# A change to a kernel

A Trainium2 kernel in raw Bass for eight cores. Each change is traced through the code before it is run; then its result is given, and at the end why.

## The inputs

From the reference program:

~~~python
kernel_name = 'mk_decoder_preln_d1_seqx_r4_27d2e2'
~~~

The reference program's inputs, by name, type and shape, before any split over the cores:

~~~text
x: float32 [16, 256, 256]
ctx_1024: float32 [16, 256, 256]
mask_1x1xSxS2_ik0: int32 [1, 1, 256, 256]
L0_attn_Wq: float32 [256, 256]
L0_attn_Wk: float32 [256, 256]
L0_attn_Wv: float32 [256, 256]
L0_xattn_wq: float32 [256, 256]
L0_xattn_wk: float32 [256, 256]
L0_xattn_wv: float32 [256, 256]
L0_xattn_wo: float32 [256, 256]
L0_ffn_w1: float32 [8, 256, 128]
L0_ffn_b1: float32 [8, 128]
L0_ffn_w2: float32 [8, 128, 256]
L0_ffn_b2: float32 [8, 256]
L0_ffn_centroids: float32 [8, 256]
L0_ffn_w_route: float32 [8, 256]
~~~

## The kernel

This version passes the check below. Parts that the changes do not touch are left out, as marked.

~~~python
from contextlib import ExitStack
import concourse.bass as bass
from concourse import mybir
ALU = mybir.AluOpType
ACT = mybir.ActivationFunctionType
AX_X = mybir.AxisListType.X
F32 = mybir.dt.float32
F32R = mybir.dt.float32r
BF16 = mybir.dt.bfloat16
I32 = mybir.dt.int32
NCORES = 8
BATCHES = 16
NB = BATCHES // NCORES
P = 128
S = 256
T = S // P
D = 256
C = D // P
# ... lines 19 to 24 left out
MASKED = -float(2 ** 32)
# ... lines 26 to 35 left out
NGROUPS = NB * H // GROUP
NPROBS = 8
GROWS = 96
HEADS = NB * H
# ... lines 40 to 54 stand in the diff
MAX_STEP = {GROUP * g + GROUP: g for g in range(NGROUPS)}
PV_STEP = {GROUP * g + GROUP - 1 + LAG + PV_LAG: g for g in range(NGROUPS)}
AHEAD = {40: 1, 41: 1}
AFTER = [("hidden0", 0), ("hidden1", 0), ("natural0", 1), ("natural1", 1), ("hidden2", 0), ("gatesT", 0),
# ... lines 59 to 66 left out
NBANKS = 7
CROSS_BANKS = (4, 5, 6)
def place_work():
    bank, turn, uses = {}, {}, [0] * NBANKS
    def put(item, k):
        bank[item] = k
        uses[k] += 1
        turn[item] = uses[k]
    for item in BEFORE:
        if item[0] not in WARM:
            put(item, BEFORE_BANK[item])
    before = list(uses)
# ... lines 79 to 87 left out
    for name, b in AFTER:
        if (name, b) == FREED:
            held = []
        for piece in {"sum0": ["out0", "out1"], "sum1": [], "sum2": [], "rest2": [], "rest3": []}.get(name, [name]):
            k = next(j % NBANKS for j in range(k + 1, k + 1 + NBANKS) if j % NBANKS not in held)
            put((piece, b), k)
        if name == "sum0":
# ... lines 95 to 102 stand in the diff
    if value > 0:
        engine.wait_ge(semaphore, value)
def decoder_layer(nc, x, ctxT_in, mask, Wq, Wk, weights, w1, b1, w2, b2, cent, routes,
                  c_ident, c_onehot, c_cos, c_sin, out):
    with ExitStack() as stack:
        def sb(name, shape, dt=F32):
            return stack.enter_context(nc.sbuf_tensor(name, shape, dt))
# ... lines 110 to 113 left out
        def sem(name):
            return stack.enter_context(nc.semaphore(name))
# ... lines 116 to 119 left out
        ident = sb("ident", [P, P])
        ident_b = sb("ident_b", [P, P], BF16)
        cos_k = sb("cos_k", [P, S])
        sin_k = sb("sin_k", [P, S])
        cos_q = sb("cos_q", [P, S])
        sin_q = sb("sin_q", [P, S])
        onehot = sb("onehot", [GROWS, E, P], F32R)
        wqk = parts("wqk", [P, C, D])
# ... lines 128 to 131 left out
        minus = sb("minus", [H, S], F32R)
# ... lines 133 to 135 left out
        cwT = parts("cwT", [P, C, 2 * E])
        cent_s = sb("cent_s", [E, D])
        cent_sq = sb("cent_sq", [E, D])
        cent_n = sb("cent_n", [E, 8])
# ... lines 140 to 146 stand in the diff
        three_c = sb("three_c", [P, 4])
        sixteenth_c = sb("sixteenth_c", [P, T])
        power_c = sb("power_c", [P, 4])
        xr = sb("xr", [P, NB, T, D])
# ... lines 151 to 159 left out
        first = [parts(f"first{b}", [P, C, S]) for b in range(NB)]
        second = [parts(f"second{b}", [P, C, S]) for b in range(NB)]
        third = [parts(f"third{b}", [P, C, S]) for b in range(NB)]
        xT = x2T = first
# ... lines 164 to 170 stand in the diff
        ctxT = parts("ctxT", [P, C, NB * S])
        rope = [sb(f"rope{j}", [P, 2, 2 * S], F32R) for j in range(2)]
        kstack = sb("kstack", [P, H, S], F32R)
        qstack = sb("qstack", [P, NB, H, S], F32R)
        vals = [sb(f"vals{b}", [P, T, H, VW]) for b in range(NB)]
        maxima = sb("maxima", [P, NB, T, H])
        mrow = sb("mrow", [GROUP, 2, S], F32R)
        probs = sb("probs", [P, NPROBS, T, S])
        att = sb("att", [P, GROUP, S])
        att_rec = sb("att_rec", [P, NB, T, H])
        logits_s = sb("logits_s", [P, NB, S])
# ... lines 182 to 190 left out
        gatesT = [sb(f"gatesT{b}", [GROWS, S], F32R) for b in range(NB)]
        w2s = [qstack[:, 0, 8 * k:8 * k + 8, :] for k in range(2)]
        gated = [[t[:, 8 * k:8 * k + 8, :] for k in range(2)] for t in (kstack[:], qstack[:, 1])]
        hidden = [probs[:, 4 * b:4 * b + 4].rearrange("p a t s -> p (a t) s") for b in range(NB)]
        raw_qk = [probs[:, 0], probs[:, 1]]
        raw_mask = probs[:, 2].bitcast(I32)
# ... lines 197 to 200 left out
        loaded = {name: sem(f"{name}_loaded") for name in const_names}
        raw_loaded = [sem("raw_Wq_loaded"), sem("raw_Wk_loaded")]
        weight_loaded = [sem(f"weight{i}_loaded") for i in range(5)]
# ... lines 204 to 212 left out
        ident_rounded = sem("ident_rounded")
        mask_made = sem("mask_made")
        alive_spread = sem("alive_spread")
# ... lines 216 to 219 left out
        weights_split = [sem(f"weight{i}_split") for i in range(5)]
# ... lines 221 to 230 left out
        work_ready = [sem(f"bank{k}_ready") for k in range(NBANKS)]
# ... lines 232 to 236 left out
        ln_newton = sem("ln_newton")
        ln_centred = sem("ln_centred")
        xn_ready = [sem(f"xn{b}_ready") for b in range(NB)]
        cosn_ready = sem("cosn_ready")
# ... lines 241 to 250 stand in the diff
        q_mixed = sem("q_mixed")
        q_summed = sem("q_summed")
        q_rounded = sem("q_rounded")
        q_split = sem("q_split")
# ... lines 255 to 275 left out
        def W(name, b):
            return work_ps[BANK[name, b]]
        def begin(pe, name, b):
            wait(pe, work_copied[BANK[name, b]], TURN[name, b] - 1)
        def ready(engine, name, b):
# ... lines 281 to 296 stand in the diff
            if b == 0:
                places = [probs[:, k].rearrange("p t s -> p (t s)") for k in range(2)]
                return [place.bitcast(F32R) for place in places], (places[1], places[0])
            places = [rope[0][:, k] for k in range(2)]
            return places, (places[1].bitcast(F32), places[0].bitcast(F32))
        block = stack.enter_context(nc.Block())
        @block.sync
        def _(sp):
# ... lines 305 to 310 left out
            sp.dma_start(ident[:], c_ident).then_inc(loaded["ident"], 16)
# ... lines 312 to 316 left out
            sp.dma_start(raw_mask, mask.rearrange("a b (t p) k -> p (a b t) k", p=P)).then_inc(loaded["mask"], 16)
            sp.dma_start(cos_k[:], c_cos).then_inc(loaded["cos"], 16)
            sp.dma_start(sin_k[:], c_sin).then_inc(loaded["sin"], 16)
            load_weight(WQ)
            load_weight(WV)
            sp.dma_start(cent_s[:], cent).then_inc(loaded["cent"], 16)
            sp.wait_ge(minus_set, 1)
            sp.wait_ge(stacks_zeroed, 1)
            for b in range(NB):
                row = STACK_AT[b] + QROWS
                sp.dma_start(kstack[row:row + 1].bitcast(F32), minus[:].bitcast(F32)).then_inc(loaded["minus"], 16)
            sp.dma_start(raw_routes[:], routes).then_inc(loaded["routes"], 16)
            sp.dma_start(b1T[:], b1).then_inc(loaded["b1"], 16)
# ... lines 330 to 339 left out
            sp.dma_start(raw_onehot, c_onehot.rearrange("r (e p) -> r e p", e=E)).then_inc(loaded["onehot"], 16)
# ... lines 341 to 378 left out
        def _(pool):
# ... lines 380 to 393 left out
            def inverse_norm(b):
# ... lines 395 to 397 left out
                def then(ins):
                    done[0] += 1
                    ins.then_inc(cosn_ready, 1)
                    pool.wait_ge(cosn_ready, done[0])
                then(g.tensor_tensor(plain, value, power_c[:, 0:2], ALU.pow))
                g.tensor_tensor(nw[:, n, 0, 2:4], plain, half_c[:, 0:2], ALU.mult)
                then(g.tensor_tensor(nw[:, n, 1, 2:4], plain, plain, ALU.mult))
                then(g.tensor_tensor(nw[:, n, 2, 2:4], nw[:, n, 1, 2:4], value, ALU.mult))
                then(g.tensor_tensor(nw[:, n, 1, 2:4], three_c[:, 0:2], nw[:, n, 2, 2:4], ALU.subtract))
                then(g.tensor_tensor(exact, nw[:, n, 1, 2:4], nw[:, n, 0, 2:4], ALU.mult))
                pool.wait_ge(ln_newton, 3 * n + 3)
# ... lines 409 to 414 stand in the diff
                pool.wait_ge(weights_rounded, nth)
                low_part(wT[1][:, i], raw_weight[i], wT[0][:, i]).then_inc(weights_split[i], 1)
            def split_context(c):
                pool.wait_ge(ctx_rounded, c + 1)
                low_part(ctxT[1][:, c], raw_ctx[:, c], ctxT[0][:, c]).then_inc(ctx_split, 1)
            def mix_keys(b, c):
                pool.wait_ge(k_paired[b], c + 1)
                pool.wait_ge(loaded["sin"], 16)
                pairs = keys_raw(c)[1][:, b * S:(b + 1) * S]
                g.tensor_tensor(pairs, pairs, sin_k[:], ALU.mult).then_inc(k_mixed[b], 1)
            def sum_keys(b, c):
                turned, pairs = (t[:, b * S:(b + 1) * S] for t in keys_raw(c))
# ... lines 427 to 429 left out
                else:
                    copied(pool, "keys", c)
                g.tensor_tensor(turned, turned, pairs, ALU.add).then_inc(k_summed[b], 1)
            def split_keys(b, c):
# ... lines 434 to 443 stand in the diff
                for c in range(C):
                    k = slice(c * S, (c + 1) * S)
                    pool.wait_ge(q_paired, c + 1)
                    g.tensor_tensor(pairs[:, k], pairs[:, k], sin_q[:], ALU.mult).then_inc(q_mixed, 1)
                    pool.wait_ge(q_mixed, C + c + 1)
                    if c == C - 1:
                        copied(pool, "queries", b)
                    else:
                        pool.wait_ge(q_turned_first, 1)
                    g.tensor_tensor(turned[:, k], turned[:, k], pairs[:, k], ALU.add).then_inc(q_summed, 1)
                    pool.wait_ge(q_rounded, C * b + c + 1)
                    low_part(lo[:, k], turned[:, k], hi[:, k]).then_inc(q_split, 1)
            def split_experts(i):
                pool.wait_ge(experts_rounded, i + 1)
                hi, lo = experts_parts(i)
                low_part(lo, raw_experts[:], hi).then_inc(experts_split, 1)
            def low_gated(b, i):
                pool.wait_ge(gated_rounded, 4 * b + i + 1)
                k = slice(2 * i, 2 * i + 2)
                low_part(gated[b][1][:, k], hidden[b][:, k], gated[b][0][:, k]).then_inc(gated_split[b][i], 1)
            def centroid_norms():
# ... lines 465 to 468 left out
                g.tensor_tensor(cent_n[:, 3:4], cent_n[:, 2:3], cent_n[:, 2:3], ALU.mult).then_inc(cent_newton, 1)
                pool.wait_ge(cent_newton, 2)
                g.tensor_tensor(cent_n[:, 4:5], cent_n[:, 3:4], v, ALU.mult).then_inc(cent_newton, 1)
                pool.wait_ge(cent_newton, 3)
                g.tensor_scalar(cent_n[:, 5:6], cent_n[:, 4:5], -0.5, 1.5, ALU.mult, ALU.add).then_inc(cent_newton, 1)
# ... lines 474 to 479 stand in the diff
            root(0, 1)
# ... lines 481 to 503 stand in the diff
            split_keys(1, 0)
            sum_keys(1, 1)
            root(1, 1)
            split_keys(1, 1)
            split_weight(WO, 5)
# ... lines 509 to 511 left out
            turn_queries(1)
            pool.wait_ge(b2_rounded, 1)
            pool.wait_ge(q_split, NB * C)
            low_part(b2s[64:GROWS], b2raw[64:GROWS], b2s[64:GROWS]).then_inc(b2_split, 1)
# ... lines 516 to 520 left out
            low_part(cwT[1][:], raw_routes[:], cwT[0][:]).then_inc(routes_split, 1)
# ... lines 522 to 532 left out
        def _(act):
# ... lines 534 to 536 left out
            def round_weight(i):
                act.wait_ge(weight_loaded[i], 16)
                a.copy(wT[0][:, i], raw_weight[i]).then_inc(weights_rounded, 1)
            def round_context(c):
                act.wait_ge(ctx_loaded[c], 16)
                a.copy(ctxT[0][:, c], raw_ctx[:, c]).then_inc(ctx_rounded, 1)
            def round_experts(i):
                act.wait_ge(experts_loaded[i], 16)
                a.copy(experts_parts(i)[0], raw_experts[:]).then_inc(experts_rounded, 1)
            def round_out(name, b):
# ... lines 547 to 554 stand in the diff
                a.copy(rope[c][:, 0, k], keys_raw(c)[0][:, k]).then_inc(k_rounded[b], 1)
            def centre(l, b):
                n = NB * l + b
                act.wait_ge(ln_var, n + 1)
                for t in range(T):
                    last = a.activation(rows[b][:, t], xr[:, b, t], ACT.Identity, bias=neg_mean[:, n, t:t + 1])
                last.then_inc(ln_centred, 1)
            def scale_rows(l, b):
                n = NB * l + b
                act.wait_ge(ln_centred, l + 1)
                act.wait_ge(ln_newton, 3 * n + 3)
                for t in range(T):
                    last = a.activation(rows[b][:, t], rows[b][:, t], ACT.Copy, scale=rstd[:, n, t:t + 1])
                last.then_inc(xn_ready[b], 1)
            def round_queries(b, c):
# ... lines 570 to 576 stand in the diff
                taken(a.copy(vals[b][:, :, :, 0:DK], W("values", b)[:].rearrange("p t (h d) -> p t h d", h=H)),
                      "values", b)
            def spread_alive():
# ... lines 580 to 591 stand in the diff
                taken(a.copy(maskT[:], W("maskT", 0)[:]), "maskT", 0)
            def self_softmax(b):
                act.wait_ge(self_bias_ready, b + 1)
                for t in range(T):
                    last = a.activation(rows[b][:, t], W("selfS", b)[:, t], ACT.Exp, bias=self_bias[:, b, t:t + 1],
                                        accum_out=self_sum[:, b, t:t + 1])
                taken(last, "selfS", b)
            def softmax(i):
# ... lines 600 to 604 left out
                a.activation(probs[:, i % NPROBS], scoresT_ps[i % 2][:], ACT.Exp, scale=INV_SQRT_DK).then_inc(
                    probs_ready, 1)
            def round_maxima(g):
                ready(act, "max", g)
                wait(act, mrow_loaded[g % 2], 16 * (g // 2))
                taken(a.copy(mrow[:, g % 2], W("max", g)[0:GROUP, 0, :]), "max", g)
            def copy_attention(k):
                act.wait_ge(pv_done, 2 * k + 2)
                half = k % 2
                if half == 0 and k:
                    copied(act, "natural1", 0)
                a.copy(att[:, 2 * half:2 * half + 2, :], pv_ps[:]).then_inc(att_copied, 1)
            def scaled_logits(b):
# ... lines 618 to 620 left out
                taken(a.activation(logits_s[0:2 * E, b], W("logits", b)[0:2 * E, 0, :], ACT.Copy,
                                   scale=logit_scale[:]), "logits", b)
# ... lines 623 to 625 left out
            def gates_out(b):
                ready(act, "gatesT", b)
                a.copy(gatesT[b][:], W("gatesT", b)[0:GROWS, 0, :]).then_inc(gatesT_rounded, 1)
            def expert_rows(b, i):
                name = f"hidden{i}"
                ready(act, name, b)
                for k in range(2):
                    e = 2 * i + k
                    last = a.activation(hidden[b][:, e], W(name, b)[:, k], ACT.Gelu, bias=b1T[:, e:e + 1])
                taken(last, name, b)
            def round_gated(b, i):
                copied(act, f"gate{i}", b)
                a.copy(gated[b][0][:, 2 * i:2 * i + 2], hidden[b][:, 2 * i:2 * i + 2]).then_inc(gated_rounded, 1)
            act.wait_ge(work_ready[BANK["wqk", 0]], TURN["wqk", 0])
            a.activation(wqk[0][:], W("wqk", 0)[:], ACT.Copy, scale=INV_SQRT_D).then_inc(wqk_rounded, 1)
            round_out("xT", 0)
            round_weight(WV_SELF)
            round_weight(WK)
            round_out("selfY", 0)
# ... lines 645 to 664 stand in the diff
            round_out("selfV", 1)
            round_out("selfPT", 1)
            copy_values(0)
            for c in range(C):
                round_keys(1, c)
            round_weight(WO)
            act.wait_ge(loaded["routes"], 16)
            a.copy(cwT[0][:], raw_routes[:]).then_inc(routes_rounded, 1)
            def round_constants():
                act.wait_ge(b2_loaded, 48)
                a.copy(b2s[:], b2raw[:]).then_inc(b2_rounded, 1)
                act.wait_ge(loaded["b1"], 16)
                act.wait_ge(loaded["onehot"], 16)
                a.copy(onehot[:], raw_onehot).then_inc(onehot_rounded, 1)
            round_constants()
            centre(1, 1)
            during = {2: [lambda: copy_values(1)], 3: [lambda: scale_rows(1, 1)], 4: [lambda: round_out("x2T", 1)],
                      6: [lambda: round_experts(0)],
                      8: [lambda: round_queries(1, 0)], 11: [lambda: round_queries(1, 1)],
                      20: [lambda: round_experts(1)], 28: [lambda: round_out("attT", 0)],
                      36: [lambda: round_out("x3T", 0)], 37: [lambda: scaled_logits(0)],
# ... lines 686 to 722 left out
        def _(dve):
# ... lines 724 to 726 left out
            def moments(l, b):
# ... lines 728 to 746 left out
                if l < 2 and b == 1:
                    v.tensor_scalar(neg_mean[:, n, 0:2], mv[:, n, 0:2, 0], -1.0, None, ALU.mult)
                v.tensor_scalar(var[:, n, 0:2], mv[:, n, 0:2, 1], EPS, None, ALU.add).then_inc(ln_var, 1)
                v.tensor_scalar(nw[:, n, 0, 0:2], mv[:, n, 0:2, 1], EPS, -0.5, ALU.add, ALU.mult).then_inc(
                    ln_newton, 1)
            def normalise(l, b):
# ... lines 753 to 756 left out
                for t in range(T):
                    last = v.tensor_scalar(nw[:, n, 1, t:t + 1], nw[:, n, 0, t:t + 1], guess[t], guess[t], ALU.mult,
                                           ALU.mult)
                last.then_inc(ln_newton, 1)
                dve.wait_ge(ln_newton, 3 * n + 2)
                for t in range(T):
                    last = v.tensor_scalar(rstd[:, n, t:t + 1], nw[:, n, 1, t:t + 1], 1.5, guess[t], ALU.add, ALU.mult)
# ... lines 764 to 767 left out
                for t in range(T):
                    last = v.tensor_scalar(rows[b][:, t], xr[:, b, t], mv[:, n, t, 0:1], rstd[:, n, t:t + 1],
                                           ALU.subtract, ALU.mult)
                last.then_inc(xn_ready[b], 1)
            def split_out(name, b):
# ... lines 773 to 791 stand in the diff
                    self_bias_ready, 1)
            def add_self_attention(b):
                copied(dve, "selfS", b)
                v.reciprocal(self_rec[:, b], self_sum[:, b]).then_inc(self_rec_ready, 1)
                dve.wait_ge(self_rec_ready, b + 1)
                ready(dve, "selfO", b)
                for t in range(T):
                    last = v.scalar_tensor_tensor(xr[:, b, t], W("selfO", b)[:, t], self_rec[:, b, t:t + 1],
                                                  xr[:, b, t], ALU.mult, ALU.add)
                taken(last, "selfO", b)
            def turn_keys(b, c):
                k = slice(b * S, (b + 1) * S)
                turned, pairs = (t[:, k] for t in keys_raw(c))
                ready(dve, "keys", c)
                dve.wait_ge(loaded["cos"], 16)
                v.stream_shuffle(pairs, W("keys", c)[:, b], PAIRS).then_inc(k_paired[b], 1)
                ins = v.tensor_tensor(turned, W("keys", c)[:, b], cos_k[:], ALU.mult)
                if b == 0:
# ... lines 810 to 833 stand in the diff
                for k in range(NB):
                    dve.wait_ge(k_stacked[C * k], 48)
                turned, pairs = queries_parts(b)[1]
                for c in range(C):
                    k = slice(c * S, (c + 1) * S)
                    v.stream_shuffle(pairs[:, k], W("queries", b)[:, c], PAIRS).then_inc(q_paired, 1)
                    ins = v.tensor_tensor(turned[:, k], W("queries", b)[:, c], cos_q[:], ALU.mult)
                    if c == C - 1:
                        taken(ins, "queries", b)
                    else:
                        ins.then_inc(q_turned_first, 1)
            def head_max(i):
# ... lines 846 to 850 left out
                for t in range(T):
                    ps = scores_ps[i % 2][:, t]
                    last = v.tensor_tensor_reduce(ps, ps, maskN[:, t], 1.0, LOWEST, ALU.add, ALU.max,
                                                  maxima[:, b, t, h:h + 1])
                last.then_inc(max_found, 1)
            def normalise_attention(b, t):
                name = f"natural{t}"
                ready(dve, name, b)
                heads = W(name, b)[:].rearrange("p a (g w) -> p (a g) w", w=VW)
# ... lines 860 to 901 left out
            def gates_low_part(b):
                dve.wait_ge(gatesT_rounded, b + 1)
                taken(v.tensor_tensor(gatesT[b][32:32 + E], W("gatesT", b)[32:32 + E, 0, :],
                                      gatesT[b][32:32 + E].bitcast(F32), ALU.subtract), "gatesT", b)
            def apply_gate(b, i):
                name = f"gate{i}"
                copied(dve, f"hidden{i}", b)
                ready(dve, name, b)
                k = slice(2 * i, 2 * i + 2)
                taken(v.tensor_tensor(hidden[b][:, k], hidden[b][:, k], W(name, b)[:], ALU.mult), name, b)
# ... lines 912 to 914 left out
            def low_gated(b, i):
                dve.wait_ge(gated_rounded, 4 * b + i + 1)
                k = slice(2 * i, 2 * i + 2)
                v.tensor_tensor(gated[b][1][:, k], hidden[b][:, k], gated[b][0][:, k].bitcast(F32),
                                ALU.subtract).then_inc(gated_split[b][i], 1)
            def add_experts(b, t):
                name = f"out{t}"
                ready(dve, name, b)
                taken(v.tensor_tensor(xr[:, b, t], xr[:, b, t], W(name, b)[:, 0], ALU.add), name, b)
            moments(0, 0)
            normalise(0, 0)
            dve.wait_ge(wqk_rounded, 1)
            taken(v.scalar_tensor_tensor(wqk[1][:], W("wqk", 0)[:], INV_SQRT_D, wqk[0][:].bitcast(F32), ALU.mult,
                                         ALU.subtract), "wqk", 0)
            split_out("xT", 0)
# ... lines 930 to 952 stand in the diff
            turn_keys(1, 1)
            split_out("selfPT", 1)
            def centroid_squares():
                dve.wait_ge(loaded["cent"], 16)
                carry(5)
                v.tensor_tensor_reduce(cent_sq[:], cent_s[:], cent_s[:], 1.0, 0.0, ALU.mult, ALU.add,
# ... lines 959 to 961 left out
            during = {0: [lambda: add_self_attention(1)], 1: [lambda: moments(1, 1)], 2: [lambda: normalise(1, 1)],
                      5: [lambda: split_out("x2T", 1)], 7: [lambda: pair_queries(1)], 18: [centroid_squares],
                      27: [lambda: normalise_attention(0, 0), lambda: normalise_attention(0, 1)],
                      29: [lambda: split_out("attT", 0)], 31: [lambda: add_attention(0), lambda: moments(2, 0)],
                      33: [lambda: normalise(2, 0), lambda: round_experts(2)], 36: [lambda: split_out("x3T", 0)],
# ... lines 967 to 1001 left out
        def _(pe):
            t_ = nc.tensor
            def transposed(dst, src):
                for c in range(C):
                    for t in range(T):
                        last = t_.transpose(dst[:, c, t * P:(t + 1) * P], src[:, t, c * P:(c + 1) * P], ident[:])
                return last
            def accumulate(dst, factors):
# ... lines 1010 to 1012 left out
                for i, (left, right) in enumerate(terms):
                    last = t_.matmul(dst, left, right, start=i == 0, stop=i == len(terms) - 1)
                return last
            def product(dst, left, right, late=1, low_ready=None, other_ready=None):
                other, low = ((0, 1), (1, 0)) if late == 0 else ((1, 0), (0, 1))
                for ready_, (l, r) in ((None, (0, 0)), (other_ready, other), (low_ready, low)):
                    if ready_:
                        ready_()
                    for m in range(2):
                        for c in range(C):
                            last = t_.matmul(dst[:, m], left[l][:, c, m * P:(m + 1) * P], right[r][:, c, :],
# ... lines 1024 to 1029 stand in the diff
            def of_batch(b):
                return [t[:, :, b * S:(b + 1) * S] for t in ctxT]
            def make_wqk(ps):
                for w in raw_loaded:
                    pe.wait_ge(w, 16)
                for m in range(2):
                    for c in range(C):
                        last = t_.matmul(ps[:, m], raw_qk[0][:, c, m * P:(m + 1) * P], raw_qk[1][:, c, :],
                                         start=c == 0, stop=c == C - 1)
                return last
            def keep_warm(n):
                for _ in range(n):
# ... lines 1042 to 1048 stand in the diff
                    last = make_wqk(ps)
                elif name in ("xT", "x2T", "x3T"):
                    pe.wait_ge(xn_ready[b], ("xT", "x2T", "x3T").index(name) + 1)
                    pe.wait_ge(loaded["ident"], 16)
                    last = transposed(ps, rows[b])
# ... lines 1054 to 1065 stand in the diff
                elif name == "selfO":
                    copied(pe, "selfV", b)
                    pe.wait_ge(rounded["selfPT"], b + 1)
                    last = product(ps, selfPT[b], selfV[b], 0, lambda: copied(pe, "selfPT", b))
                elif name == "keys":
                    pe.wait_ge(ctx_split, C)
                    wk = weight(WK)
                    last = accumulate(ps[:].rearrange("p b t -> p (b t)"),
                                      [([w[:, c, b * P:(b + 1) * P] for w in wk], [x_[:, c, :] for x_ in ctxT])
# ... lines 1075 to 1080 stand in the diff
                elif name == "alive":
                    pe.wait_ge(alive_spread, T)
                    for t in range(T):
                        last = t_.matmul(ps[:, 0, t * P:(t + 1) * P], alive_b[:, t], ident[:], start=True, stop=True)
                elif name == "maskT":
                    pe.wait_ge(mask_ready, T)
                    last = transposed(ps, maskN[:])
                elif name == "max":
                    pe.wait_ge(max_found, GROUP * b + GROUP)
                    batch, h = divmod(GROUP * b, H)
                    for t in range(T):
                        last = t_.transpose(ps[0:GROUP, 0, t * P:(t + 1) * P], maxima[:, batch, t, h:h + GROUP], ident[:])
                elif name.startswith("natural"):
                    t = int(name[7])
                    pe.wait_ge(att_copied, 2 * b + 2)
                    flat = ps[:].rearrange("p a b -> p (a b)")
                    for g in range(GROUP):
                        last = t_.transpose(flat[:, g * P:(g + 1) * P], att[:, g, t * P:(t + 1) * P], ident[:])
                elif name == "attT":
                    for t in range(T):
                        copied(pe, f"natural{t}", b)
                    last = transposed(ps, rows[b])
                elif name == "wo":
                    pe.wait_ge(rounded["attT"], b + 1)
                    last = product(ps, attT[b], weight(WO), 0, lambda: copied(pe, "attT", b))
                elif name == "logits":
                    pe.wait_ge(rounded["x3T"], b + 1)
# ... lines 1108 to 1135 left out
                if halves[-1] == 1:
                    last.then_inc(work_ready[BANK[name, b]], 1)
            def sum_experts(b, products):
# ... lines 1139 to 1149 left out
                for e, part, t in pieces:
# ... lines 1151 to 1158 left out
                    if (e, part) == SUMS[-1]:
                        last.then_inc(work_ready[BANK[f"out{t}", b]], 1)
# ... lines 1161 to 1173 left out
            def scoresT(i):
# ... lines 1175 to 1178 left out
                if i == 0:
                    pe.wait_ge(loaded["minus"], 16 * NB)
                    copied(pe, "maskT", 0)
                    pe.wait_ge(ident_rounded, 1)
# ... lines 1183 to 1185 left out
                for t in range(T):
                    t_.matmul(scoresT_ps[i % 2][:, t], kstack[0:STACK_END[b], h, t * P:(t + 1) * P],
                              qstack[0:STACK_END[b], b, h, :],
                              start=True, stop=False)
                    last = t_.matmul(scoresT_ps[i % 2][:, t], ident_b[:], maskT[:, t], start=False, stop=True)
                last.then_inc(scoresT_ready, 1)
            def attend(g):
# ... lines 1193 to 1196 left out
                if g % (H // GROUP) == 0:
                    copied(pe, "values", b)
                for t in range(T):
                    for j in range(GROUP):
                        last = t_.matmul(pv_ps[VW * j:VW * j + VW, g % 2], vals[b][:, t, h0 + j, :],
                                         probs[:, (GROUP * g + j) % NPROBS, t], start=t == 0, stop=t == T - 1)
                last.then_inc(pv_done, 1)
# ... lines 1204 to 1209 stand in the diff
                if step < HEADS:
                    scores(step)
                if step < len(RAMP_WARM):
                    keep_warm(RAMP_WARM[step])
# ... lines 1214 to 1223 left out
            for name, b in AFTER[sum(AHEAD.values()):]:
                if name.startswith("sum"):
                    sum_experts(b, SUMMED[name])
                elif name.startswith("rest"):
                    work(f"hidden{name[4]}", b, (1,))
                elif (name, b) in HALVED:
# ... lines 1230 to 1232 left out
def shape_constants():
    import numpy as np
    ident = np.eye(P, dtype=np.float32)
# ... lines 1236 to 1245 left out
def kernel(x, ctx_1024, mask_1x1xSxS2_ik0, L0_attn_Wq, L0_attn_Wk, L0_attn_Wv, L0_xattn_wq, L0_xattn_wk, L0_xattn_wv,
# ... lines 1247 to 1251 left out
    def turned(w):
# ... lines 1253 to 1255 left out
    whole = {
# ... lines 1257 to 1269 left out
    whole = {name: np.ascontiguousarray(a) for name, a in whole.items()}
    per_core = []
    for core in range(NCORES):
# ... lines 1273 to 1286 left out
~~~

## The check

Each version is built for the chip and then run in the instruction-level simulator with its race detector on. The run must end, and the outputs must be finite and agree with the reference within bounds. A version can fail by a data race, a semaphore race, a deadlock, NaN or inf, wrong values, a read of memory that it has not written, or a refusal by the build. The simulator fills memory that was never written with NaN and refuses most reads of bytes that still belong to an earlier tile. The race detector takes semaphore waits and drains, with what follows from them, as order. Queue order serves between TensorE's matmuls and transposes, except in the row-tile case below; on another engine it does not order a compute instruction's write after an earlier compute instruction's read, whatever the distance. It also counts as data races, when nothing orders them, two engines on one PSUM bank and 32-partition quadrant, reads included; two matmuls from different row tiles of one tiling mode into one bank and quadrant; and two Pool instructions in which different Q7 cores both read or both write the same 16 partitions, the cores being counted from each operand's start partition. A wait on an engine's compute instruction covers its earlier compute instructions. Most reads of SBUF or PSUM bytes last written under another tensor's name are refused, padding included.

## Change 1, to the kernel above

~~~diff
--- before.py
+++ after.py
@@ -40,15 +40,16 @@
 LAG = 8
 PV_LAG = 2
 STEPS = HEADS + LAG + PV_LAG
-WARM = {"warm0": 10, "warm1": 2, "warm2": 2, "warm3": 3}
+WARM = {"warm0": 21, "warm1": 2, "warm2": 1, "warm3": 3}
 RAMP_WARM = [0, 2, 2, 2, 2, 2, 2, 2, 1, 2, 1, 1]
 BEFORE = [("warm0", 0), ("wqk", 0), ("xT", 0), ("selfY", 0), ("warm1", 0), ("selfS", 0), ("selfV", 0), ("selfPT", 0),
-          ("warm2", 0), ("selfO", 0), ("xT", 1), ("keys", 0), ("keys", 1), ("alive", 0), ("x2T", 0), ("selfY", 1),
-          ("queries", 0), ("maskT", 0), ("selfS", 1), ("selfV", 1), ("values", 0), ("warm3", 0), ("selfPT", 1)]
+          ("xT", 1), ("warm2", 0), ("selfO", 0), ("keys", 0), ("keys", 1), ("selfY", 1), ("alive", 0), ("x2T", 0),
+          ("queries", 0), ("second_queries", 0), ("maskT", 0), ("selfS", 1), ("selfV", 1), ("values", 0), ("warm3", 0),
+          ("selfPT", 1)]
 BEFORE_BANK = {("wqk", 0): 0, ("xT", 0): 1, ("selfY", 0): 2, ("selfS", 0): 3, ("selfV", 0): 4, ("selfPT", 0): 6,
-               ("selfO", 0): 0, ("xT", 1): 5, ("keys", 0): 1, ("keys", 1): 2, ("alive", 0): 4, ("x2T", 0): 3,
-               ("selfY", 1): 5, ("queries", 0): 0, ("maskT", 0): 6, ("selfS", 1): 3, ("selfV", 1): 4,
-               ("values", 0): 5, ("selfPT", 1): 6}
+               ("xT", 1): 5, ("selfO", 0): 0, ("keys", 0): 1, ("keys", 1): 2, ("selfY", 1): 3, ("alive", 0): 4,
+               ("x2T", 0): 5, ("queries", 0): 0, ("second_queries", 0): 6, ("maskT", 0): 4, ("selfS", 1): 3,
+               ("selfV", 1): 5, ("values", 0): 4, ("selfPT", 1): 6}
 DURING = {0: [("selfO", 1)], 2: [("values", 1)], 4: [("x2T", 1)], 7: [("queries", 1)],
           27: [("natural0", 0), ("natural1", 0)], 28: [("attT", 0)], 31: [("wo", 0)], 36: [("x3T", 0)],
           37: [("logits", 0)], 39: [("logitsT", 0)]}
@@ -95,8 +96,8 @@
             held = [bank["out0", b], bank["out1", b]]
     return bank, turn, before
 BANK, TURN, USES_BEFORE = place_work()
-BY_POOL = ("xT", "selfY")
 SPLIT = ("xT", "selfY", "selfV", "selfPT", "x2T", "attT", "x3T")
+FIRST_QUERIES = ("queries", "second_queries")
 WV_SELF, WQ, WK, WV, WO = range(5)
 PAIRS = [i ^ HC for i in range(32)]
 def wait(engine, semaphore, value):
@@ -140,7 +141,7 @@
         logit_scale = sb("logit_scale", [2 * E, 1])
         maskN = sb("maskN", [P, T, S])
         maskT = sb("maskT", [P, T, S], BF16)
-        minus_alive = sb("minus_alive", [P, T])
+        dead = sb("dead", [P, T])
         alive_b = sb("alive_b", [P, T, P])
         carrier = sb("carrier", [P, 8])
         half_c = sb("half_c", [P, 4])
@@ -164,7 +165,6 @@
         selfY = selfPT = attT = second
         selfV = x3T = third
         parts_of = {"xT": xT, "selfY": selfY, "selfV": selfV, "selfPT": selfPT, "x2T": x2T, "attT": attT, "x3T": x3T}
-        whole = {name: sb(f"{name}_whole", [P, C, S]) for name in BY_POOL}
         self_bias = sb("self_bias", [P, NB, T])
         self_sum = sb("self_sum", [P, NB, T])
         self_rec = sb("self_rec", [P, NB, T])
@@ -241,10 +241,10 @@
         self_bias_ready = sem("self_bias_ready")
         self_rec_ready = sem("self_rec_ready")
         rounded = {name: sem(f"{name}_rounded") for name in SPLIT}
-        pool_split = {name: sem(f"{name}_pool_split") for name in BY_POOL}
         k_turned = sem("k_turned")
         k_paired, k_mixed, k_summed, k_rounded, k_split = (
             [sem(f"k{b}_{step}") for b in range(NB)] for step in ("paired", "mixed", "summed", "rounded", "split"))
+        q_shuffled = sem("q_shuffled")
         q_turned = sem("q_turned")
         q_paired = sem("q_paired")
         q_turned_first = sem("q_turned_first")
@@ -281,16 +281,12 @@
             engine.wait_ge(work_ready[BANK[name, b]], TURN[name, b])
         def copied(engine, name, b):
             engine.wait_ge(work_copied[BANK[name, b]], TURN[name, b])
-        def split(engine, name, b):
-            if b == 1 and name in BY_POOL:
-                engine.wait_ge(pool_split[name], 1)
-            else:
-                copied(engine, name, b)
         def taken(ins, name, b):
             ins.then_inc(work_copied[BANK[name, b]], 1)
         def experts_parts(i):
             return [(t[:, i] if i < 2 else u[:, 4 * (i - 2):4 * (i - 1)]).rearrange("p a b -> p (a b)")
                     for t, u in zip(w1s, w2s)]
+        first_mixed = probs[:, 0].rearrange("p t s -> p (t s)")
         def keys_raw(c):
             return rope[c][:, 1].bitcast(F32), rope[c][:, 0].bitcast(F32)
         def queries_parts(b):
@@ -409,6 +405,9 @@
                 then(g.tensor_tensor(cosn[:, b, 0], exact, rstd[:, n, 0:2], ALU.mult))
                 then(g.tensor_tensor(cosn[:, b, 1], cosn[:, b, 0], var[:, n, 0:2], ALU.mult))
                 g.tensor_tensor(cosn[:, b, 2], cosn[:, b, 1], sixteenth_c[:], ALU.mult).then_inc(cosn_ready, 1)
+            def mask_bits():
+                pool.wait_ge(loaded["mask"], 16)
+                g.tensor_scalar(maskN[:], raw_mask, 0.0, MASKED, ALU.is_equal, ALU.mult).then_inc(mask_made, 1)
             def low_part(dst, src, hi):
                 return g.tensor_tensor(dst, src, hi.bitcast(F32), ALU.subtract)
             def split_weight(i, nth):
@@ -434,10 +433,6 @@
                 k = slice(b * S, (b + 1) * S)
                 pool.wait_ge(k_rounded[b], c + 1)
                 low_part(rope[c][:, 1, k], keys_raw(c)[0][:, k], rope[c][:, 0, k]).then_inc(k_split[b], 1)
-            def split_out(name, b):
-                copied(pool, name, b)
-                hi, lo = parts_of[name][b]
-                low_part(lo[:], whole[name][:], hi[:]).then_inc(pool_split[name], 1)
             def turn_queries(b):
                 (hi, lo), (turned, pairs) = queries_parts(b)
                 copied(pool, "alive", 0)
@@ -474,6 +469,8 @@
                 pool.wait_ge(cent_newton, 4)
                 g.tensor_tensor(logit_scale[0:E], cent_n[:, 5:6], cent_n[:, 2:3], ALU.mult).then_inc(cent_newton, 1)
             root(0, 0)
+            pool.wait_ge(loaded["ident"], 16)
+            g.tensor_copy(ident_b[:], ident[:]).then_inc(ident_rounded, 1)
             pool.wait_ge(xn_ready[0], 1)
             zero_queries(0, 0)
             split_weight(WV_SELF, 1)
@@ -481,23 +478,21 @@
             split_weight(WK, 2)
             split_context(0)
             split_context(1)
+            mask_bits()
+            split_weight(WQ, 3)
             zero_queries(0, 1)
-            split_weight(WQ, 3)
             root(1, 0)
             pool.wait_ge(xn_ready[0], 2)
-            split_out("xT", 1)
             mix_keys(0, 0)
             sum_keys(0, 0)
             mix_keys(0, 1)
             split_keys(0, 0)
             sum_keys(0, 1)
             split_keys(0, 1)
-            split_out("selfY", 1)
             pool.wait_ge(ctx_split, C)
             for b in range(NB):
                 g.memset(vals[b][:, :, :, DK:VW], 1.0).then_inc(vals_set, 1)
             split_weight(WV, 4)
-            pool.wait_ge(q_split, C)
             mix_keys(1, 0)
             sum_keys(1, 0)
             mix_keys(1, 1)
@@ -547,8 +542,6 @@
                 ready(act, name, b)
                 hi, lo = parts_of[name][b]
                 a.copy(hi[:], W(name, b)[:]).then_inc(rounded[name], 1)
-                if b == 1 and name in BY_POOL:
-                    taken(a.copy(whole[name][:], W(name, b)[:]), name, b)
             def round_keys(b, c):
                 k = slice(b * S, (b + 1) * S)
                 act.wait_ge(k_summed[b], c + 1)
@@ -570,7 +563,7 @@
                 act.wait_ge(q_summed, C * b + c + 1)
                 k = slice(c * S, (c + 1) * S)
                 (hi, lo), (turned, pairs) = queries_parts(b)
-                a.copy(hi[:, k], turned[:, k]).then_inc(q_rounded, 1)
+                a.copy(hi[:, k], W(FIRST_QUERIES[c], 0)[:, 0] if b == 0 else turned[:, k]).then_inc(q_rounded, 1)
             def copy_values(b):
                 ready(act, "values", b)
                 act.wait_ge(vals_set, b + 1)
@@ -580,12 +573,12 @@
                 act.wait_ge(mask_made, 2)
                 act.wait_ge(loaded["ident"], 16)
                 for t in range(T):
-                    a.activation(alive_b[:, t], ident[:], ACT.Identity, bias=minus_alive[:, t:t + 1], scale=0.0).then_inc(
-                        alive_spread, 1)
+                    a.activation(alive_b[:, t], dead[:, t:t + 1].to_broadcast([P, P]), ACT.Copy, bias=1.0,
+                                 scale=1.0 / MASKED).then_inc(alive_spread, 1)
             def make_mask():
                 act.wait_ge(mask_made, 2)
                 for t in range(T):
-                    a.activation(maskN[:, t], maskN[:, t], ACT.Identity, bias=minus_alive[:, t:t + 1]).then_inc(
+                    a.activation(maskN[:, t], maskN[:, t], ACT.Identity, bias=dead[:, t:t + 1]).then_inc(
                         mask_ready, 1)
             def copy_mask():
                 ready(act, "maskT", 0)
@@ -645,20 +638,20 @@
             round_context(0)
             round_context(1)
             centre(0, 1)
+            scale_rows(0, 1)
             self_softmax(0)
             round_out("selfV", 0)
             round_out("selfPT", 0)
-            scale_rows(0, 1)
+            round_out("xT", 1)
             round_weight(WQ)
-            round_out("xT", 1)
+            round_weight(WV)
             spread_alive()
-            round_weight(WV)
+            round_out("selfY", 1)
             round_out("x2T", 0)
             make_mask()
             round_keys(0, 0)
-            round_out("selfY", 1)
+            round_queries(0, 0)
             round_keys(0, 1)
-            round_queries(0, 0)
             round_queries(0, 1)
             copy_mask()
             self_softmax(1)
@@ -773,19 +766,15 @@
                 dve.wait_ge(rounded[name], b + 1)
                 hi, lo = parts_of[name][b]
                 taken(v.tensor_tensor(lo[:], W(name, b)[:], hi[:].bitcast(F32), ALU.subtract), name, b)
-            def mask_bits():
-                dve.wait_ge(loaded["mask"], 16)
-                v.tensor_scalar(maskN[:], raw_mask, 0.0, -MASKED, ALU.not_equal, ALU.mult).then_inc(mask_made, 1)
             def find_alive():
                 dve.wait_ge(mask_made, 1)
-                v.tensor_reduce(minus_alive[:], maskN[:], AX_X, ALU.max, negate=True).then_inc(mask_made, 1)
+                v.tensor_reduce(dead[:], maskN[:], AX_X, ALU.max, negate=True).then_inc(mask_made, 1)
             def turned_masks():
                 ready(dve, "alive", 0)
                 dve.wait_ge(loaded["cos"], 16)
                 dve.wait_ge(loaded["sin"], 16)
-                v.scalar_tensor_tensor(cos_q[:], W("alive", 0)[:, 0, :], 1.0 / MASKED, cos_k[:], ALU.mult, ALU.mult)
-                taken(v.scalar_tensor_tensor(sin_q[:], W("alive", 0)[:, 0, :], 1.0 / MASKED, sin_k[:], ALU.mult,
-                                             ALU.mult), "alive", 0)
+                v.tensor_tensor(cos_q[:], cos_k[:], W("alive", 0)[:, 0, :], ALU.mult)
+                taken(v.tensor_tensor(sin_q[:], sin_k[:], W("alive", 0)[:, 0, :], ALU.mult), "alive", 0)
             def self_maximum(b):
                 ready(dve, "selfS", b)
                 v.tensor_reduce(self_bias[:, b], W("selfS", b)[:], AX_X, ALU.max, negate=True).then_inc(
@@ -810,24 +799,31 @@
                     ins.then_inc(k_turned, 1)
                 else:
                     taken(ins, "keys", c)
-            def turn_queries(b, c):
-                ready(dve, "queries", b)
-                copied(dve, "alive", 0)
-                turned, pairs = (t[:, c * S:(c + 1) * S] for t in queries_parts(b)[1])
-                ps = W("queries", b)[:, c]
-                v.stream_shuffle(pairs, ps, PAIRS).then_inc(q_turned, 1)
-                ins = v.tensor_tensor(turned, ps, cos_q[:], ALU.mult)
-                if c == C - 1:
-                    taken(ins, "queries", b)
+            def pair_first_queries(c):
+                ready(dve, FIRST_QUERIES[c], 0)
+                ps = W(FIRST_QUERIES[c], 0)
+                v.stream_shuffle(ps[:, 1], ps[:, 0], PAIRS).then_inc(q_shuffled, 1)
+            def turn_first_queries(c):
+                dve.wait_ge(q_shuffled, c + 1)
+                ps = W(FIRST_QUERIES[c], 0)
+                v.tensor_tensor(ps[:, 0], ps[:, 0], cos_q[:], ALU.mult).then_inc(q_turned, 1)
+            def mix_first_queries(c):
+                dve.wait_ge(q_shuffled, c + 1)
+                ps = W(FIRST_QUERIES[c], 0)
+                v.tensor_tensor(first_mixed[:, c * S:(c + 1) * S], ps[:, 1], sin_q[:], ALU.mult).then_inc(q_mixed, 1)
+            def sum_first_queries(c):
                 dve.wait_ge(q_turned, c + 1)
-                v.tensor_tensor(pairs, pairs, sin_q[:], ALU.mult).then_inc(q_mixed, 1)
                 dve.wait_ge(q_mixed, c + 1)
-                v.tensor_tensor(turned, turned, pairs, ALU.add).then_inc(q_summed, 1)
-            def split_queries(b, c):
-                dve.wait_ge(q_rounded, C * b + c + 1)
+                ps = W(FIRST_QUERIES[c], 0)
+                v.tensor_tensor(ps[:, 0], ps[:, 0], first_mixed[:, c * S:(c + 1) * S], ALU.add).then_inc(q_summed, 1)
+            def split_first_queries(c):
+                dve.wait_ge(q_rounded, c + 1)
                 k = slice(c * S, (c + 1) * S)
-                (hi, lo), (turned, pairs) = queries_parts(b)
-                v.tensor_tensor(lo[:, k], turned[:, k], hi[:, k].bitcast(F32), ALU.subtract).then_inc(q_split, 1)
+                hi, lo = queries_parts(0)[0]
+                ps = W(FIRST_QUERIES[c], 0)
+                v.tensor_tensor(lo[:, k], ps[:, 0], hi[:, k].bitcast(F32), ALU.subtract).then_inc(q_split, 1)
+                dve.wait_ge(q_split, c + 1)
+                taken(v.memset(carrier[:, 6 + c:7 + c], 0.0), FIRST_QUERIES[c], 0)
             def pair_queries(b):
                 copied(dve, "alive", 0)
                 ready(dve, "queries", b)
@@ -930,23 +926,29 @@
             moments(0, 1)
             split_out("selfY", 0)
             normalise(0, 1)
-            dve.wait_ge(loaded["ident"], 16)
-            v.tensor_copy(ident_b[:], ident[:]).then_inc(ident_rounded, 1)
             self_maximum(0)
-            mask_bits()
             split_out("selfV", 0)
             split_out("selfPT", 0)
+            split_out("xT", 1)
             add_self_attention(0)
             moments(1, 0)
             find_alive()
             normalise(1, 0)
             turn_keys(0, 0)
+            split_out("selfY", 1)
             split_out("x2T", 0)
             turn_keys(0, 1)
             turned_masks()
             for c in range(C):
-                turn_queries(0, c)
-                split_queries(0, c)
+                pair_first_queries(c)
+            turn_first_queries(0)
+            mix_first_queries(0)
+            turn_first_queries(1)
+            sum_first_queries(0)
+            mix_first_queries(1)
+            split_first_queries(0)
+            sum_first_queries(1)
+            split_first_queries(1)
             self_maximum(1)
             turn_keys(1, 0)
             split_out("selfV", 1)
@@ -1024,6 +1026,20 @@
                                              start=(l, r, m, c) == (0, 0, 0, 0),
                                              stop=(l, r) == low and m == 1 and c == C - 1)
                 return last
+            def first_queries():
+                pe.wait_ge(rounded["x2T"], 1)
+                for name in FIRST_QUERIES:
+                    begin(pe, name, 0)
+                wq = weight(WQ)
+                for l, r in ((0, 0), (1, 0), (0, 1)):
+                    if r == 1:
+                        copied(pe, "x2T", 0)
+                    for m, name in enumerate(FIRST_QUERIES):
+                        for c in range(C):
+                            last = t_.matmul(W(name, 0)[:, 0], wq[l][:, c, m * P:(m + 1) * P], x2T[0][r][:, c, :],
+                                             start=(l, r, c) == (0, 0, 0), stop=r == 1 and c == C - 1)
+                        if r == 1:
+                            last.then_inc(work_ready[BANK[name, 0]], 1)
             def weight(i):
                 pe.wait_ge(weights_split[i], 1)
                 return [t[:, i] for t in wT]
@@ -1042,7 +1058,7 @@
                     t_.matmul(pv_ps[:].rearrange("p a b -> p (a b)"), nc.const_aps.tensor(1.0, [P, P], BF16),
                               nc.const_aps.tensor(1.0, [P, 2 * S], BF16), start=True, stop=True)
             def work(name, b, halves=(0, 1)):
-                if halves[0] == 0:
+                if halves[0] == 0 and (name, b) != ("queries", 0):
                     begin(pe, name, b)
                 ps = W(name, b)
                 if name == "wqk":
@@ -1054,12 +1070,12 @@
                 elif name == "selfY":
                     pe.wait_ge(wqk_rounded, 1)
                     pe.wait_ge(rounded["xT"], b + 1)
-                    last = product(ps, wqk, xT[b], 1, lambda: split(pe, "xT", b), lambda: copied(pe, "wqk", 0))
+                    last = product(ps, wqk, xT[b], 1, lambda: copied(pe, "xT", b), lambda: copied(pe, "wqk", 0))
                 elif name == "selfV":
                     last = product(ps, xT[b], weight(WV_SELF))
                 elif name == "selfS":
                     pe.wait_ge(rounded["selfY"], b + 1)
-                    last = product(ps, selfY[b], xT[b], 0, lambda: split(pe, "selfY", b))
+                    last = product(ps, selfY[b], xT[b], 0, lambda: copied(pe, "selfY", b))
                 elif name == "selfPT":
                     copied(pe, "selfS", b)
                     last = transposed(ps, rows[b])
@@ -1075,6 +1091,9 @@
                                        for c in range(C)])
                 elif name == "values":
                     last = product(ps, of_batch(b), weight(WV))
+                elif (name, b) == ("queries", 0):
+                    first_queries()
+                    return
                 elif name == "queries":
                     pe.wait_ge(rounded["x2T"], b + 1)
                     last = product(ps, weight(WQ), x2T[b], 1, lambda: copied(pe, "x2T", b))
@@ -1204,6 +1223,8 @@
             for name, b in BEFORE:
                 if name in WARM:
                     keep_warm(WARM[name])
+                elif name == "second_queries":
+                    continue
                 else:
                     work(name, b)
             for step in range(STEPS):
~~~

### Trace

1. The hunks, in order.
   - `WARM` counts change. `BEFORE` is reordered and gains `second_queries`. `BEFORE_BANK` is remapped.
   - `BY_POOL`, `whole`, `pool_split`, both pool `split_out` calls and the helper `split` go; `FIRST_QUERIES` arrives.
   - `minus_alive` becomes `dead`, and semaphore `q_shuffled` and view `first_mixed` (`probs[:, 0]`) appear.
   - Pool gains `mask_bits` and the `ident_b` copy, swaps `zero_queries(0, 1)` with the WQ split, and loses `pool.wait_ge(q_split, C)`.
   - ACT loses the `whole` copy, rounds batch 0 queries from PSUM, spreads `dead`, and is reordered.
   - DVE gets the first-query chain, new `turned_masks`, `split_out` of xT and selfY for batch 1, and a `carrier` memset.
   - PE gets `first_queries` and a `continue` for the second name.

2. Bank turns, by hand from `BEFORE`.
   - 0: wqk 1, selfO 2, queries 3.
   - 1: xT 1, keys0 2. 2: selfY 1, keys1 2.
   - 3: selfS 1, selfY(1) 2, selfS(1) 3.
   - 4: selfV 1, alive 2, maskT 3, values 4.
   - 5: xT(1) 1, x2T 2, selfV(1) 3.
   - 6: selfPT 1, second_queries 2, selfPT(1) 3.

   Each `begin` waits on `TURN - 1`. The two first-query names are begun together, needing `work_copied[0] >= 2` and `work_copied[6] >= 1`; `work` skips its own `begin` for `("queries", 0)`. `place_work` assigns turns even to the name that PE skips, and `first_queries` increments bank 6 for it. The counts agree.

3. Mask arithmetic: is the sign kept? `ALU.is_equal, ALU.mult` with `MASKED` gives -2^32 where masked and zero elsewhere. `negate=True` over the max gives `dead` = 2^32 on a fully masked row and 0 otherwise. `make_mask` adds it: a dead row becomes 0, another keeps -2^32. `spread_alive` computes dead/MASKED + 1, which is 0 or 1 exactly, and `turned_masks` multiplies by that. The mask after `make_mask` and the 0 or 1 that multiplies cos and sin are the old values.

4. Mask ordering. Pool increments `mask_made` to 1 after the mask load; DVE `find_alive` waits 1 and makes it 2; ACT waits 2. The DVE increment cannot precede Pool's. `raw_mask` is in SBUF, so Pool may read it. `ident_b` is now written by Pool after `loaded["ident"]`, and PE still waits `ident_rounded`.

5. PE `first_queries`. For each m the start flag is at (0,0,c=0), in its own bank, so one bank's `first_mm` does not clear the other's bits; the Trainium skill's PSUM page limits the zero region to one bank. The terms are hi·hi, low weight·hi, and hi·low x2T, the latter after `copied(pe, "x2T", 0)`. With r=1, m=0 ends and increments bank 0, then m=1 fills bank 6. DVE may begin on bank 0 while PE writes bank 6: no shared bank.

6. DVE first-query chain, c=0. `stream_shuffle(ps[:, 1], ps[:, 0])` makes `q_shuffled` 1. `turn_first_queries` overwrites `ps[:, 0]` after waiting 1, so the write follows the shuffle's read. Does anything order reads of `cos_q` and `sin_q` after `turned_masks`? The shuffles come later in the DVE queue, and a wait on one covers earlier instructions, so `q_shuffled >= 1` closes it. The sum waits `q_turned >= 1` and `q_mixed >= 1`. For c=1 the values are 2, 2, 2. Each tensor op has one PSUM input, as the Trainium skill requires, and all PSUM writes are fp32.

7. Bank sharing by ACT and DVE. ACT `round_queries(0, 0)` reads bank 0 after `q_summed >= 1`. Between `sum_first_queries(0)` and `split_first_queries(0)` DVE only issues `mix_first_queries(1)`, on bank 6. The split waits `q_rounded >= 1`. Next, `sum_first_queries(1)` touches bank 6 while ACT waits for `q_summed >= 2`; the last split waits `q_rounded >= 2`. No collision arises.

8. Does `first_mixed` clash with `hi`? `queries_parts(0)` gives `hi` as probs slot 0 and `lo` as slot 1. Slot 0 columns c·256 to c·256+255 hold the mixed product until the sum reads them; ACT overwrites them with `hi` only after `q_summed >= c + 1`. Both uses are under the tensor `probs`. The earlier reader of slots 0 and 1 is `make_wqk`; DVE waited `wqk_rounded`, which ACT sets after `work_ready`. Closed.

9. Bank release. `taken(v.memset(carrier[:, 6 + c:7 + c], 0.0), ...)` follows `q_split >= c + 1`, so split and ACT reads are finished. Whether other carrier users touch columns 6 and 7 is in left-out lines.

10. The removed Pool wait `q_split >= C`. `mix_keys(1, 0)` still waits `k_paired[1] >= 1`, from `turn_keys(1, 0)`, which follows the whole query chain on DVE; the order is kept. Can Pool's later increments of `q_split` or `q_mixed` satisfy DVE's waits? Pool's batch 1 work waits `q_paired`, incremented after this chain. They cannot.

11. Removed `split` and `whole`. `selfY(1)` and `selfS(1)` now wait on `copied`, supplied by DVE `split_out("xT", 1)` and `split_out("selfY", 1)`, each behind `rounded[...] >= 2`. ACT and DVE thereby take one bank in turn.

12. Deadlock, early part. `scale_rows(0, 1)` precedes `self_softmax(0)` and needs `ln_newton >= 6`, from DVE `normalise(0, 1)`, issued before `self_maximum(0)`. Pool's `root(0, 1)` needs only the first weight rounded, earlier on ACT. PE does xT(1) before selfO; ACT rounds selfV, selfPT, xT(1), and DVE splits in that order before `add_self_attention(0)`. That agrees.

13. Deadlock, middle. `spread_alive` waits for `find_alive`, behind selfO, which PE issues before keys. Pool's WQ split needs ACT's third weight, rounded before `spread_alive`; then `root(1, 0)` feeds `normalise(1, 0)` and x2T. DVE takes keys0, selfY(1), x2T, keys1; ACT rounds selfY(1) then x2T.

14. Deadlock, end. ACT places `round_queries(0, 0)` between the two key rounds. Its sum needs no later Pool work, and Pool's `split_keys(0, 0)` needs only the first key round. Then copy_mask frees bank 4 for values, and `copy_values(0)` stands after `round_out("selfPT", 1)` as PE does. No cycle is found.

15. Weighing. The riskiest new access is ACT's write of `hi` over `first_mixed`, closed by `act.wait_ge(q_summed, C * b + c + 1)`. Left-out stacking DMAs see unchanged `q_split` totals. The forecast is that the version passes, with residual risk in unseen carrier users and bank placement.

Verdict before the run: it passes the check (chance of passing: 82 in 100).

### Result

The version passed the check.

## Why change 1 passed

A near version failed with a data race:

~~~text
PsumBankConflict: PSUM bank conflict (core 0): Activation READ(scores0_ps) and the earlier DVE WRITE(scores0_ps) both use PSUM bank 0, partitions 0-31, and nothing orders them: the earlier instruction is DVE instruction #66 and engine Activation is only synchronized with DVE instructions through #65.
Prior Instruction I-725 : DVE TensorTensor wait:S[q_shuffled]>=2 out=[dt.float32@scores0_ps_set+256:[[512, 128], [1, 256]]] in=[dt.float32@scores0_ps_set+256:[[512, 128], [1, 256]], dt.float32@cos_q_set:[[256, 128], [1, 256]]] op=AluOpType.mult  update:S[q_turned]++1
[cut]
~~~

From that version to this one (the hunks that bear on the fault; 6 others are left out):

~~~diff
--- before.py
+++ after.py
@@ -45,9 +45,10 @@
 BEFORE = [("warm0", 0), ("wqk", 0), ("xT", 0), ("selfY", 0), ("warm1", 0), ("selfS", 0), ("selfV", 0), ("selfPT", 0),
           ("xT", 1), ("warm2", 0), ("selfO", 0), ("keys", 0), ("keys", 1), ("selfY", 1), ("alive", 0), ("x2T", 0),
-          ("queries", 0), ("maskT", 0), ("selfS", 1), ("selfV", 1), ("values", 0), ("warm3", 0), ("selfPT", 1)]
+          ("queries", 0), ("second_queries", 0), ("maskT", 0), ("selfS", 1), ("selfV", 1), ("values", 0), ("warm3", 0),
+          ("selfPT", 1)]
 BEFORE_BANK = {("wqk", 0): 0, ("xT", 0): 1, ("selfY", 0): 2, ("selfS", 0): 3, ("selfV", 0): 4, ("selfPT", 0): 6,
                ("xT", 1): 5, ("selfO", 0): 0, ("keys", 0): 1, ("keys", 1): 2, ("selfY", 1): 3, ("alive", 0): 4,
-               ("x2T", 0): 5, ("queries", 0): 0, ("maskT", 0): 6, ("selfS", 1): 3, ("selfV", 1): 5,
-               ("values", 0): 6, ("selfPT", 1): 4}
+               ("x2T", 0): 5, ("queries", 0): 0, ("second_queries", 0): 6, ("maskT", 0): 4, ("selfS", 1): 3,
+               ("selfV", 1): 5, ("values", 0): 4, ("selfPT", 1): 6}
 DURING = {0: [("selfO", 1)], 2: [("values", 1)], 4: [("x2T", 1)], 7: [("queries", 1)],
           27: [("natural0", 0), ("natural1", 0)], 28: [("attT", 0)], 31: [("wo", 0)], 36: [("x3T", 0)],
@@ -97,4 +98,5 @@
 BANK, TURN, USES_BEFORE = place_work()
 SPLIT = ("xT", "selfY", "selfV", "selfPT", "x2T", "attT", "x3T")
+FIRST_QUERIES = ("queries", "second_queries")
 WV_SELF, WQ, WK, WV, WO = range(5)
 PAIRS = [i ^ HC for i in range(32)]
@@ -563,5 +564,5 @@
                 k = slice(c * S, (c + 1) * S)
                 (hi, lo), (turned, pairs) = queries_parts(b)
-                a.copy(hi[:, k], W("queries", 0)[:, c] if b == 0 else turned[:, k]).then_inc(q_rounded, 1)
+                a.copy(hi[:, k], W(FIRST_QUERIES[c], 0)[:, 0] if b == 0 else turned[:, k]).then_inc(q_rounded, 1)
             def copy_values(b):
                 ready(act, "values", b)
@@ -800,32 +801,30 @@
                     taken(ins, "keys", c)
             def pair_first_queries(c):
-                if c:
-                    dve.wait_ge(q_mixed, c)
-                v.stream_shuffle(W("alive", 0)[:, 1], W("queries", 0)[:, c], PAIRS).then_inc(q_shuffled, 1)
+                ready(dve, FIRST_QUERIES[c], 0)
+                ps = W(FIRST_QUERIES[c], 0)
+                v.stream_shuffle(ps[:, 1], ps[:, 0], PAIRS).then_inc(q_shuffled, 1)
+            def turn_first_queries(c):
+                dve.wait_ge(q_shuffled, c + 1)
+                ps = W(FIRST_QUERIES[c], 0)
+                v.tensor_tensor(ps[:, 0], ps[:, 0], cos_q[:], ALU.mult).then_inc(q_turned, 1)
             def mix_first_queries(c):
                 dve.wait_ge(q_shuffled, c + 1)
-                ps, pairs = W("queries", 0)[:, c], W("alive", 0)[:, 1]
-                v.tensor_tensor(ps, ps, cos_q[:], ALU.mult).then_inc(q_turned, 1)
-                ins = v.tensor_tensor(first_mixed[:, c * S:(c + 1) * S], pairs, sin_q[:], ALU.mult)
-                ins.then_inc(q_mixed, 1)
-                if c == C - 1:
-                    dve.wait_ge(q_mixed, C)
-                    taken(v.memset(carrier[:, 6:7], 0.0), "alive", 0)
+                ps = W(FIRST_QUERIES[c], 0)
+                v.tensor_tensor(first_mixed[:, c * S:(c + 1) * S], ps[:, 1], sin_q[:], ALU.mult).then_inc(q_mixed, 1)
             def sum_first_queries(c):
                 dve.wait_ge(q_turned, c + 1)
                 dve.wait_ge(q_mixed, c + 1)
-                ps = W("queries", 0)[:, c]
-                v.tensor_tensor(ps, ps, first_mixed[:, c * S:(c + 1) * S], ALU.add).then_inc(q_summed, 1)
+                ps = W(FIRST_QUERIES[c], 0)
+                v.tensor_tensor(ps[:, 0], ps[:, 0], first_mixed[:, c * S:(c + 1) * S], ALU.add).then_inc(q_summed, 1)
             def split_first_queries(c):
                 dve.wait_ge(q_rounded, c + 1)
                 k = slice(c * S, (c + 1) * S)
                 hi, lo = queries_parts(0)[0]
-                ins = v.tensor_tensor(lo[:, k], W("queries", 0)[:, c], hi[:, k].bitcast(F32), ALU.subtract)
-                ins.then_inc(q_split, 1)
-                if c == C - 1:
-                    dve.wait_ge(q_split, C)
-                    taken(v.memset(carrier[:, 7:8], 0.0), "queries", 0)
+                ps = W(FIRST_QUERIES[c], 0)
+                v.tensor_tensor(lo[:, k], ps[:, 0], hi[:, k].bitcast(F32), ALU.subtract).then_inc(q_split, 1)
+                dve.wait_ge(q_split, c + 1)
+                taken(v.memset(carrier[:, 6 + c:7 + c], 0.0), FIRST_QUERIES[c], 0)
             def pair_queries(b):
-                dve.wait_ge(turning_ready, 1)
+                copied(dve, "alive", 0)
                 ready(dve, "queries", b)
                 for k in range(NB):
@@ -941,9 +940,9 @@
             turn_keys(0, 1)
             turned_masks()
-            ready(dve, "queries", 0)
-            dve.wait_ge(turning_ready, 1)
-            pair_first_queries(0)
+            for c in range(C):
+                pair_first_queries(c)
+            turn_first_queries(0)
             mix_first_queries(0)
-            pair_first_queries(1)
+            turn_first_queries(1)
             sum_first_queries(0)
             mix_first_queries(1)
@@ -1028,4 +1027,18 @@
                                              stop=(l, r) == low and m == 1 and c == C - 1)
                 return last
+            def first_queries():
+                pe.wait_ge(rounded["x2T"], 1)
+                for name in FIRST_QUERIES:
+                    begin(pe, name, 0)
+                wq = weight(WQ)
+                for l, r in ((0, 0), (1, 0), (0, 1)):
+                    if r == 1:
+                        copied(pe, "x2T", 0)
+                    for m, name in enumerate(FIRST_QUERIES):
+                        for c in range(C):
+                            last = t_.matmul(W(name, 0)[:, 0], wq[l][:, c, m * P:(m + 1) * P], x2T[0][r][:, c, :],
+                                             start=(l, r, c) == (0, 0, 0), stop=r == 1 and c == C - 1)
+                        if r == 1:
+                            last.then_inc(work_ready[BANK[name, 0]], 1)
             def weight(i):
                 pe.wait_ge(weights_split[i], 1)
~~~

The riskiest place is ACT reading batch 0's summed queries from PSUM while DVE still works on the other half. The rule, from the check and the Trainium skill's PSUM page, is that two engines may not use one bank × quadrant at once, whatever the columns.

In the near version both halves lay in `W("queries", 0)`, bank 0. ACT's copy of half 0 waits only for `q_summed >= 1`. DVE then issued `mix_first_queries(1)`, whose first instruction multiplies half 1 in place by `cos_q`. The message names that write: `+256`, wait `q_shuffled>=2`, DVE instruction #66, with ACT synchronised only through #65. #65 is likely `sum_first_queries(0)`, and the reader likely ACT's copy of half 0; the ACT line is cut.

Two changes prevent this. `FIRST_QUERIES` puts the halves in banks 0 and 6. The `cos_q` product also becomes `turn_first_queries(1)`, issued before `sum_first_queries(0)`, so ACT's wait covers it. After that sum DVE issues only `mix_first_queries(1)`, which reads bank 6, then blocks at `dve.wait_ge(q_rounded, c + 1)` before touching bank 0. `sum_first_queries(1)` uses bank 6 while ACT waits for `q_summed >= 2`. Either change alone was not run.

On a chip. No chip run of this version is shown, and a pass in the simulator leaves that open.

The trace in hindsight. The forecast was right. Step 7 decided it, with the real DVE order and both banks.

Step 12 is false in "needs only the first weight rounded": the printed Pool lines before `root(0, 1)` also wait `loaded["ident"]` at 16 and `xn_ready[0]` at 1, and the body of `root` is left out.

Step 14 is false in "as PE does": PE issues values, warm3, then selfPT(1), while ACT rounds selfPT(1) before copying values. No cycle follows, since PE does not need that copy to issue selfPT(1) in bank 6.

Steps 9 and 15 left carrier columns 6 and 7 and the stacking DMAs to unprinted lines; the pass shows no simulator fault there.

To carry over. When a PSUM tile is worked on in place by one engine and read in halves by another, list every instruction the first engine issues after the one waited for and check its bank, not its columns.
